# A change to a kernel

A Trainium2 kernel in raw Bass. Each change is traced through the code before it is run; then its result is given, and at the end why.

## The inputs

From the reference program:

~~~python
kernel_name = 'mk_seq_postln_d1_jaxref_r8_7f67aa'
~~~

The reference program's inputs, by name, type and shape:

~~~text
L0_attn_X: float32 [1, 1024, 256]
L0_attn_W_in: float32 [768, 256]
L0_attn_b_in: float32 [768]
L0_attn_W_out: float32 [256, 256]
L0_attn_b_out: float32 [256]
L0_ffn_gate_w: float32 [256, 8]
L0_ffn_fc1_w: float32 [8, 256, 256]
L0_ffn_fc1_b: float32 [8, 256]
L0_ffn_fc2_w: float32 [8, 256, 256]
L0_ffn_fc2_b: float32 [8, 256]
L0_ffn_alpha: float32 [8]
~~~

## The kernel

This version passes the check below. Parts that the changes do not touch are left out, as marked.

~~~python
from contextlib import ExitStack
import numpy as np
import concourse.bass as bass
from concourse import mybir
ALU = mybir.AluOpType
PE, DVE, SP = mybir.EngineType.PE, mybir.EngineType.DVE, mybir.EngineType.SP
BF16 = mybir.dt.bfloat16
I32 = mybir.dt.int32
ACT = mybir.ActivationFunctionType
AX_X = mybir.AxisListType.X
F32 = mybir.dt.float32
F32R = mybir.dt.float32r
P = 128
ROPE_THETA = 10000.0
LN_EPS = 1e-5
NORM_FLOOR = 1e-12
SLOT_TILES = 14
STEPS = 21
# ... lines 19 to 26 stand in the diff
                 columns, tables, expert_w, fc2_b, out, x1_rows, pair_rows):
    _, T, D = x_tok.shape
    S = T * P
    KD = D // P
    E = expert_w.shape[0]
# ... lines 32 to 35 left out
    TS = SLOT_TILES
    RT = ROUTED
    FIRST_ROUTED = T - RT
    assert (D, KD, NH, E, T) == (256, 2, 2, 8, 8)
    with ExitStack() as ctx:
        def sb(name, shape, dt=F32):
            return ctx.enter_context(nc.sbuf_tensor(name, shape, dt))
        def sem(name):
            return ctx.enter_context(nc.semaphore(name))
        ps = ctx.enter_context(nc.psum_tensor("ps", [P, 8, 512], F32))
# ... lines 46 to 53 left out
        ones = sb("ones", [P, P], F32R)
        rtok = sb("rtok", [P, 2, T, HALF])
        rT = sb("rT", [P, 2, S])
# ... lines 57 to 63 stand in the diff
        at = [0]
# ... lines 65 to 73 stand in the diff
        fT_hi = sb("fT_hi", [P, KD, S], F32R)
        fT_lo = sb("fT_lo", [P, KD, S], F32R)
        wkv_hi = sb("wkv_hi", [P, KD, 2 * D], F32R)
# ... lines 77 to 93 left out
        acc = sb("acc", [P, T, D])
# ... lines 95 to 107 left out
        sel = sb("sel", [P, 2, T, E])
        top = sb("top", [P, 2, T])
        which = sb("which", [P, 2, T])
        gap = sb("gap", [P, T])
        th = sb("th", [P, T])
        wt = sb("wt", [P, 2, T])
        alp_of = sb("alp_of", [P, 2 * RT])
        comb0 = sb("comb0", [P, E])
        comb0T = sb("comb0T", [E, P])
# ... lines 117 to 160 stand in the diff
        y0 = sb("y0", [P, 2, D])
        g = sb("g", [P, 2, KD, P])
        w1_now = rT[:].rearrange("p a (b k d) -> p (a b) k d", b=W1_SLOTS // 2, k=KD)
        x1T = early[:, 0:KD * S].rearrange("p (t k c) -> p t k c", t=T, k=KD)
# ... lines 165 to 172 left out
        l_wq, l_wout, l_brow, l_rtok, l_rT, l_cols, l_b2, l_b2_all, l_x, l_bo = (
            sem(f"l_{n}") for n in "wq wout brow rtok rT cols b2 b2_all x bo".split())
        l_wkv = [sem(f"l_wkv{k}") for k in range(KD)]
        l_xT = [sem(f"l_xT{c}") for c in range(4)]
        l_exp, l_tab = sem("l_exp"), sem("l_tab")
        l_pair = [sem(f"l_pair{t}") for t in range(T)]
        stored, x1_stored, scattered = sem("stored"), sem("x1_stored"), sem("scattered")
        x_in = [sem(f"x_in{i}") for i in range(TS)]
        wkv_hi_ok, wkv_lo_ok, xT_hi_ok, xT_lo_ok, wq_hi_ok, wq_lo_ok = (
            sem(n) for n in "wkv_hi_ok wkv_lo_ok xT_hi_ok xT_lo_ok wq_hi_ok wq_lo_ok".split())
        kv_mm, kv_ok, rot_parts, rot_ok, vs_ok, ksq_ok, knorm_ok, kfloor_ok, krec_ok = (
            sem(n) for n in "kv_mm kv_ok rot_parts rot_ok vs_ok ksq_ok knorm_ok kfloor_ok krec_ok".split())
        q_mm, q_raw_ok, qab_ok, q_other_ok, q_rot_ok, q_sum1_ok, q_hi_ok, q_rot_lo0_ok, q_rot_lo1_ok, q_pass_lo_ok = (
            sem(n) for n in "q_mm q_raw_ok qab_ok q_other_ok q_rot_ok q_sum1_ok q_hi_ok q_rot_lo0_ok q_rot_lo1_ok q_pass_lo_ok".split())
# ... lines 187 to 196 stand in the diff
        x0T_ok, comb0_ok, comb0T_mm, comb0T_ok, d_fc1_mm, d_g_ok, d_fc2_mm, d_y_ok, d_sum_ok, pool_sum_ok = (
            sem(n) for n in "x0T_ok comb0_ok comb0T_mm comb0T_ok d_fc1_mm d_g_ok d_fc2_mm d_y_ok d_sum_ok pool_sum_ok".split())
        sum2_ok, stats2_ok, mv2_ok, sd2_ok, rstd2_ok, shift2_ok, out_ok, out_dve_ok = (
            sem(n) for n in "sum2_ok stats2_ok mv2_ok sd2_ok rstd2_ok shift2_ok out_ok out_dve_ok".split())
# ... lines 201 to 204 left out
        def tile(t):
            return slice(t * P, (t + 1) * P)
# ... lines 207 to 209 left out
        def rotary_product(t0, t1, part, c):
            tiles = slice(t0, t1)
            return (pairs((rot_a, rot_b)[part][:, tiles, :])[:, :, c, :],
                    pairs(kv[:, tiles, 0:ROT])[:, :, c if part == 0 else 1 - c, :], rtok[:, part, tiles, :])
        def rotary_sum(t0, t1, c):
            tiles = slice(t0, t1)
            return (pairs(kv[:, tiles, 0:ROT])[:, :, c, :], pairs(rot_a[:, tiles, :])[:, :, c, :],
                    pairs(rot_b[:, tiles, :])[:, :, c, :])
        EVEN, ODD = slice(0, HALF), slice(HALF, ROT)
        Q_BANK = ((4, 5), (0, 1))
# ... lines 220 to 227 stand in the diff
            _, values = nc.values_load_multi_w_load_instructions(row[0:1, s0:s1], engines=[engine], min_val=0, max_val=most,
                                                                 skip_runtime_bounds_check_because=reason)
# ... lines 230 to 236 stand in the diff
        def two(bank, i):
            return ps[:, bank[i % 2], 0:D]
        block = ctx.enter_context(nc.Block())
        @block.sync
        def _(sp):
# ... lines 242 to 260 left out
            sp.dma_start(tab[:], tables).then_inc(l_tab, 16)
            for e in range(E):
                sp.dma_start(wres[:, :, e, :], expert_w[e]).then_inc(l_exp, 16)
            for j in range(T // 2):
                if j < T // 2 - 1:
                    sp.wait_ge(x1_ok, 2 * j + 2)
                else:
                    sp.wait_ge(x1_last_ok, 2)
# ... lines 269 to 276 stand in the diff
                             expert_w[bass.ds(experts[s], 1), :, 0:KD, :].rearrange("e p k d -> p (e k) d"))\
                  .then_inc(w1_in[s % W1_SLOTS], 16)
            sp.wait_ge(scattered, 16 * TS)
            for t in range(FIRST_ROUTED, T):
# ... lines 281 to 292 left out
        def _(pool):
            g_ = nc.gpsimd
            g_.memset(raw(ones[:]), 1.0).then_inc(ones_ok, 1)
            g_.memset(ident[:], 0.0).then_inc(ident0, 1)
# ... lines 297 to 302 stand in the diff
            pool.wait_ge(l_bo, 16)
            g_.tensor_copy(bo_parts[:], bo[:]).then_inc(bo_hi_ok, 1)
            pool.wait_ge(bo_hi_ok, 1)
            g_.tensor_tensor(bo_parts[OUT_LOW:OUT_LOW + 1, :], bo[OUT_LOW:OUT_LOW + 1, :],
                            raw(bo_parts[OUT_LOW:OUT_LOW + 1, :]), ALU.subtract).then_inc(bo_ok, 1)
            pool.wait_ge(bo_ok, 1)
            pool.wait_ge(l_rtok, 16)
            for i, (t0, t1) in enumerate(POOL_ROTATES):
                pool.wait_ge(kv_ok, t1)
                for c in range(2):
                    g_.tensor_tensor(*rotary_product(t0, t1, 0, c), ALU.mult)
                    g_.tensor_tensor(*rotary_product(t0, t1, 1, c), ALU.mult).then_inc(rot_parts, 1)
# ... lines 315 to 317 left out
                g_.tensor_tensor(*rotary_sum(t0, t1, 1), ALU.add).then_inc(rot_ok, 1)
# ... lines 319 to 322 left out
            g_.tensor_tensor(qb[EVEN, 1, :], qT[ODD, half(1)], rT[ODD, 1, half(1)], ALU.mult).then_inc(q_other_ok, 1)
            pool.wait_ge(q_other_ok, 1)
            pool.wait_ge(qab_ok, 5)
            g_.tensor_tensor(qT[:, half(1)], qa[:, 1, :], qb[:, 1, :], ALU.add).then_inc(q_sum1_ok, 1)
# ... lines 327 to 337 stand in the diff
                  .then_inc(x_in[i], 16)
            def scatter(i):
                pool.wait_ge(y_ok, i + E)
                g_.indirect_dma_start(out=pair_rows[:, :],
                                      out_offset=bass.IndirectOffsetOnAxis(ap=scatter_i[:, i:i + 1], axis=0),
                                      in_=y_acc[:, i * D:(i + 1) * D], in_offset=None)\
                  .then_inc(scattered, 16)
            def dense_add(n):
                pool.wait_ge(d_y_ok, n + 1)
                if n >= 1:
# ... lines 348 to 365 stand in the diff
                scatter(i)
            for n in range(DENSE_AHEAD + 1, E + 1):
                dense_add(n)
            for t in POOL_SUMS:
                pool.wait_ge(l_pair[t], 16)
                g_.tensor_tensor(acc[:, t, :], pair(t, 0), pair(t, 1), ALU.add).then_inc(pool_sum_ok, 1)
        @block.scalar
        def _(act):
# ... lines 374 to 410 left out
            def q_raw():
                act.wait_ge(q_mm, 3)
                a.activation(qT[:, half(1)], ps[:, Q_BANK[1][0], :], ACT.Identity,
                             bias=bq[:, 0:1]).then_inc(q_raw_ok, 1)
            def q_pass(n):
                act.wait_ge(q_mm, 2 * n + 2)
                a.activation(gT_hi[:, 1, half(n)], ps[:, Q_BANK[n][1], :], ACT.Identity,
                             bias=bq[:, 1:2]).then_inc(q_hi_ok, 1)
# ... lines 419 to 432 left out
            def root(j):
                act.wait_ge(mv_ok, 2 * j + 2)
                a.activation(sd[:, 2 * j:2 * j + 2], mv[:, 2 * j:2 * j + 2, 1], ACT.Sqrt,
                             bias=eps[:]).then_inc(sd_ok, 1)
# ... lines 437 to 441 left out
            def normalise(j, src, dst, shifts, done):
                act.wait_ge(shifts, j + 1)
                for t in (2 * j, 2 * j + 1):
                    a.activation(dst[:, t, :], src[:, t, :], ACT.Identity, scale=rstd[:, t:t + 1],
                                 bias=shift[:, t:t + 1]).then_inc(done, 1)
# ... lines 447 to 454 left out
            root(3)
            x1_across(4)
# ... lines 457 to 464 stand in the diff
                    act.wait_ge(d_fc2_mm, e - 1 if e <= DENSE_AHEAD + 1 else e)
                for m in range(KD):
                    a.activation(g0[:, e % 2, m, :], two(H_BANK, e)[:, tile(m)], ACT.Gelu,
                                 bias=b1[:, e, m:m + 1]).then_inc(d_g_ok, 1)
            def dense_out(n):
# ... lines 470 to 473 left out
                a.activation(y0[:, n % 2, :], two(Y_BANK, n), ACT.Copy,
                             scale=1.0 if n == DENSE_AHEAD else comb0[:, e:e + 1]).then_inc(d_y_ok, 1)
            def gelu(s):
                act.wait_ge(fc1_mm, s + 1)
                if s >= 2:
# ... lines 479 to 490 stand in the diff
            a.copy(comb0T[:], ps[0:E, COMB_BANK, 0:P]).then_inc(comb0T_ok, 1)
# ... lines 492 to 502 stand in the diff
                    residual(s + 1)
            for e in range(DENSE_AHEAD, E):
# ... lines 505 to 507 left out
            def root2(j):
                act.wait_ge(mv2_ok, 2 * j + 2)
                a.activation(sd[:, 2 * j:2 * j + 2], mv[:, 2 * j:2 * j + 2, 1], ACT.Sqrt,
                             bias=eps[:]).then_inc(sd2_ok, 1)
            def normalise2(j):
                act.wait_ge(shift2_ok, j + 1)
                for t in (2 * j, 2 * j + 1):
                    a.activation(z[:, t, :], acc[:, t, :], ACT.Identity, scale=rstd[:, t:t + 1],
                                 bias=shift[:, t:t + 1]).then_inc(out_ok, 1)
# ... lines 517 to 524 left out
        def _(dve):
# ... lines 526 to 639 left out
            def normalise_last(src, dst, roots, recs, done):
# ... lines 641 to 643 left out
                for t in (T - 2, T - 1):
                    v.tensor_scalar(dst[:, t, :], src[:, t, :], mv[:, t, 0:1], rstd[:, t:t + 1],
                                    ALU.subtract, ALU.mult).then_inc(done, 1)
# ... lines 647 to 649 left out
            steps = [0]
            def step(ins):
                steps[0] += 1
                ins.then_inc(route, 1)
                dve.wait_ge(route, steps[0])
            def per_tile(ap):
                return ap.unsqueeze(2).to_broadcast([P, T, E])
# ... lines 657 to 667 stand in the diff
                step(v.tensor_tensor(sel[:, k, :, :], order_b, per_tile(which[:, k, :]), ALU.is_equal))
            largest(0, lg)
            step(v.scalar_tensor_tensor(out=lg2[:], in0=sel[:, 0, :, :], scalar=MASKED, in1=lg,
                                        op0=ALU.mult, op1=ALU.add))
# ... lines 672 to 788 stand in the diff
                dve.wait_ge(fc2_mm, s + 1)
                at_expert = nc.s_assert_within(s * D - offs[s], 0, (E - 1) * D,
                                               skip_runtime_bounds_check_because="a step's expert is the step less its tile")
                v.tensor_tensor(y_plus[:, s % 2, :], two(Y_BANK, s), b2_all[:, bass.ds(at_expert, D)],
                                ALU.add).then_inc(y_read, 1)
                dve.wait_ge(y_read, s + 1)
                dve.wait_ge(acc0_ok, min(s + 1, TS))
# ... lines 796 to 798 left out
                v.scalar_tensor_tensor(out=part, in0=y_plus[:, s % 2, :], scalar=w_step[:, s:s + 1], in1=part,
                                       op0=ALU.mult, op1=ALU.add).then_inc(y_ok, 1)
# ... lines 801 to 838 left out
        def _(pe):
            def product(dst, terms, opened=False):
                for k, (lh, ll, rh, rl) in enumerate(terms):
                    nc.tensor.matmul(dst, lh, rh, start=k == 0 and not opened, stop=False)
                    nc.tensor.matmul(dst, lh, rl, start=False, stop=False)
                    last = nc.tensor.matmul(dst, ll, rh, start=False, stop=k == len(terms) - 1)
# ... lines 845 to 898 left out
            def gate(t):
# ... lines 900 to 904 left out
                for k in range(KD):
                    last = nc.tensor.matmul(ps[:, LG_BANK, t * E:(t + 1) * E], x1T[:, t, k, :], gw[:, k, :],
# ... lines 907 to 943 left out
            def dense_fc1(e):
                if e >= 2:
                    pe.wait_ge(d_g_ok, 2 * e - 2)
                for m in range(KD):
                    for k in range(KD):
                        last = nc.tensor.matmul(two(H_BANK, e)[:, tile(m)], wres[:, k, e, tile(m)], x0T[:, k, :],
                                                start=k == 0, stop=k == KD - 1)
                last.then_inc(d_fc1_mm, 1)
            def dense_fc2(n):
                if n >= 2:
                    pe.wait_ge(d_y_ok, n - 1)
                if n == DENSE_AHEAD:
                    pe.wait_ge(comb0T_ok, 1)
                    nc.tensor.matmul(two(Y_BANK, n), comb0T[:], b2[:], start=True, stop=True).then_inc(d_fc2_mm, 1)
                    return
                e = dense_expert(n)
                pe.wait_ge(d_g_ok, 2 * e + 2)
                for k in range(KD):
                    last = nc.tensor.matmul(two(Y_BANK, n), g0[:, e % 2, k, :], wres[:, KD + k, e, :],
                                            start=k == 0, stop=k == KD - 1)
                last.then_inc(d_fc2_mm, 1)
            flat = chosen[:].rearrange("p t e -> p (t e)")
            def places():
                pe.wait_ge(earlier_ok, 1)
                pe.wait_ge(all_ones_ok, 2)
# ... lines 969 to 986 stand in the diff
            pe.wait_ge(z_ok, T)
            dense_fc1(0)
            dense_fc1(1)
            dense_fc2(0)
            places()
            dense_fc1(2)
            pe.wait_ge(comb0_ok, 1)
            nc.tensor.transpose(ps[0:E, COMB_BANK, 0:P], comb0[:], ident[:]).then_inc(comb0T_mm, 1)
            dense_fc2(1)
# ... lines 996 to 1013 stand in the diff
                    pe.wait_ge(xs_ok, i - 1)
                for k in range(KD):
                    last = nc.tensor.transpose(two(XS_BANK, i)[:, tile(k)], xg(i)[:, tile(k)], ident[:])
                last.then_inc(xs_mm, 1)
            def weights(blk, s):
                return wres[:, blk, :, :].rearrange("p e d -> p (e d)")[:, bass.ds(e_off[s], D)]
            def fc1(s):
                pe.wait_ge(xs_ok, min(s + 1, TS))
                pe.wait_ge(w1_in[s % W1_SLOTS], 16 * (s // W1_SLOTS + 1))
                if s >= 2:
                    pe.wait_ge(g_ok, 2 * s - 2)
# ... lines 1025 to 1029 left out
                for m in range(KD):
                    for k in range(KD):
                        last = nc.tensor.matmul(two(H_BANK, s)[:, tile(m)], w1_now[:, s % W1_SLOTS, k, tile(m)], x[:, tile(k)],
                                                start=k == 0, stop=k == KD - 1)
                last.then_inc(fc1_mm, 1)
            def fc2(s):
                pe.wait_ge(g_ok, 2 * s + 2)
                if s >= 2:
                    pe.wait_ge(y_read, s - 1)
                else:
                    pe.wait_ge(d_y_ok, DENSE_AHEAD + 1)
                for k in range(KD):
                    last = nc.tensor.matmul(two(Y_BANK, s), g[:, s % 2, k, :], weights(KD + k, s),
                                            start=k == 0, stop=k == KD - 1)
# ... lines 1044 to 1055 stand in the diff
                if s + 2 < TS:
                    x_across(s + 2)
                if s >= 1:
                    fc2(s - 1)
            pe.wait_ge(g_ok, 2 * STEPS)
            pe.wait_ge(y_read, STEPS)
# ... lines 1062 to 1064 left out
def kernel(**inputs):
# ... lines 1066 to 1069 left out
    S, D = x.shape
    T, KD, ROT = S // P, D // P, D // 2
# ... lines 1072 to 1085 left out
    E = a["ffn_gate_w"].shape[1]
    experts = np.concatenate([a["ffn_fc1_w"].reshape(E, KD, P, D), a["ffn_fc2_w"].reshape(E, KD, P, D)],
                             axis=1).transpose(0, 2, 1, 3)
    columns = np.concatenate([
        blocks(b_in[:D, None]).reshape(P, -1),
        blocks(a["ffn_gate_w"]).reshape(P, -1),
        a["ffn_fc1_b"].reshape(E, KD, P).transpose(2, 0, 1).reshape(P, -1),
# ... lines 1093 to 1111 stand in the diff
        "x_t": blocks(x.T),
        "w_kv_t": blocks(w_in[D:].T),
        "w_q_t": blocks(w_in[:D].T),
# ... lines 1115 to 1136 left out
~~~

## The check

Each version is built for the chip and then run in the instruction-level simulator with its race detector on. The run must end, and the outputs must be finite and agree with the reference within bounds. A version can fail by a data race, a semaphore race, a deadlock, NaN or inf, wrong values, a read of memory that it has not written, or a refusal by the build. The simulator fills memory that was never written with NaN and refuses most reads of bytes that still belong to an earlier tile.

## Change 1, to the kernel above

~~~diff
--- before.py
+++ after.py
@@ -19,8 +19,9 @@
 W1_SLOTS = 4
 ROUTED = 7
 DENSE_BEHIND = 1
-GATHERED_FIRST = 4
+GATHERED_FIRST = 3
 OUT_LOW = 32
+HOT_GROUPS = ((0, 8), (8, 14))
 MASKED = -3.0e38
 WARM_LOADS = 11
 def layer_kernel(nc, x_tok, x_t, w_kv_t, w_q_t, w_out_t, b_rows, b_out, rope_tok, rope_t,
@@ -57,7 +58,8 @@
         cols = sb("cols", [P, columns.shape[1]])
         bq = cols[:, 0:KD]
         gw = cols[:, KD:KD + KD * E].rearrange("p (k e) -> p k e", k=KD)
-        b1 = cols[:, KD + KD * E:KD + 2 * KD * E].rearrange("p (e k) -> p e k", k=KD)
+        b1_flat = cols[:, KD + KD * E:KD + 2 * KD * E]
+        b1 = b1_flat.rearrange("p (e k) -> p e k", k=KD)
         alp = cols[:, KD + 2 * KD * E:KD + 2 * KD * E + E]
         order = cols[:, KD + 2 * KD * E + E:KD + 2 * KD * E + 2 * E]
         tab = sb("tab", [P, tables.shape[1]])
@@ -65,9 +67,8 @@
         def table(n):
             at[0] += n
             return tab[:, at[0] - n:at[0]]
-        before_me, lane, tile_start, tile_no, choice_no = table(P), table(P), table(TS), table(2 * RT), table(2 * RT)
         base_mask = table(E * E).rearrange("p (e f) -> p e f", e=E)
-        own_lane, step_no, expert_no = table(1), table(STEPS), table(E)
+        step_end = table(STEPS * (E - 1)).rearrange("p (s e) -> p s e", s=STEPS)
         wres = sb("wres", [P, 4, E, D])
         b2 = sb("b2", [E, D])
         b2_all = sb("b2_all", [P, E * D])
@@ -117,44 +118,40 @@
         earlier = sb("earlier", [P, P], BF16)
         all_ones = sb("all_ones", [P, P], BF16)
         chosen = sb("chosen", [P, RT + 1, E], BF16)
+        chosen_sum = sb("chosen_sum", [P, E])
         base_part = sb("base_part", [P, E, E])
-        base = sb("base", [P, E])
-        place = sb("place", [P, RT, E])
+        base = sb("base", [P, E], BF16)
         place_of = sb("place_of", [P, 2 * RT, E])
         slot_i = sb("slot_i", [P, 2 * RT], I32)
         lane_i = sb("lane_i", [P, 2 * RT], I32)
-        lane_of = sb("lane_of", [P, 2 * RT])
-        tile_of = sb("tile_of", [P, 2 * RT])
-        tile_hot = sb("tile_hot", [P, 2 * RT, TS])
-        lane_hot = sb("lane_hot", [P, 2 * RT, P], BF16)
-        ids = sb("ids", [P, 2 * RT, 3], BF16)
+        lane_of = sb("lane_of", [P, 2 * RT], BF16)
+        tile_of = sb("tile_of", [P, 2 * RT], BF16)
+        step_of = sb("step_of", [P, 2 * RT], BF16)
+        lane_key = sb("lane_key", [P, P, HOT_GROUPS[0][1]], BF16)
+        tile_key = sb("tile_key", [P, TS, 2 * RT], BF16)
+        step_key = sb("step_key", [P, STEPS, 2 * RT], BF16)
+        tile_hot = sb("tile_hot", [P, TS, 2 * RT], BF16)
+        step_hot = sb("step_hot", [P, STEPS, 2 * RT], BF16)
+        lane_hot = [sb(f"lane_hot{n}", [P, P, i1 - i0], BF16) for n, (i0, i1) in enumerate(HOT_GROUPS)]
+        ids = sb("ids", [P, 2, 2 * RT], BF16)
+        tile_id = sb("tile_id", [P, 2, TS, 2 * RT], BF16)
+        alp_sel = sb("alp_sel", [P, 2 * RT, E])
         w_of = sb("w_of", [P, 2 * RT])
         w_rest = sb("w_rest", [P, 2, 2 * RT])
-        w_parts = sb("w_parts", [P, 2 * RT, 3], BF16)
-        tile_id = sb("tile_id", [P, 2 * RT, 3, TS], BF16)
-        tile_w = sb("tile_w", [P, 2 * RT, 3, TS], BF16)
+        w_parts = sb("w_parts", [P, 3, 2 * RT], BF16)
+        step_w = sb("step_w", [P, 3, STEPS, 2 * RT], BF16)
         scatter_i = sb("scatter_i", [P, TS], I32)
-        slot_lane = sb("slot_lane", [P, TS])
         gather_i = sb("gather_i", [P, TS], I32)
+        choice_i = sb("choice_i", [P, TS], I32)
         first = sb("first", [P, TS])
-        w_slot = sb("w_slot", [P, 2, TS])
-        start_i = sb("start_i", [P, E], I32)
-        start_s = sb("start_s", [P, E], I32)
-        start = sb("start", [P, E])
         passed = sb("passed", [P, STEPS, E - 1])
         eps_s = sb("eps_s", [P, STEPS])
         w_off = sb("w_off", [P, STEPS], I32)
         e_no = sb("e_no", [P, STEPS], I32)
-        tau_s = sb("tau_s", [P, STEPS])
+        b_off = sb("b_off", [P, STEPS], I32)
         y_off = sb("y_off", [P, STEPS], I32)
-        pos_s = sb("pos_s", [P, STEPS])
-        own_e = sb("own_e", [P, STEPS])
-        mask_s = sb("mask_s", [P, STEPS])
-        tau_hot = sb("tau_hot", [P, STEPS, TS])
+        step_at = sb("step_at", [P, STEPS])
         w_step = sb("w_step", [P, STEPS])
-        eps_hot = sb("eps_hot", [P, STEPS, E])
-        b1_part = sb("b1_part", [P, STEPS, KD, E])
-        b1_step = sb("b1_step", [P, STEPS, KD])
         y_plus = sb("y_plus", [P, 2, D])
         x0T = sb("x0T", [P, KD, P])
         g0 = sb("g0", [P, 2, KD, P])
@@ -187,10 +184,10 @@
         a_mm, acol_ok, wo_hi_ok, wo_lo_ok = (sem(n) for n in "a_mm acol_ok wo_hi_ok wo_lo_ok".split())
         o_mm, ones_ok, bo_hi_ok, bo_ok, z_ok, stats_ok, mv_ok, sd_ok, rstd_ok, shift_ok, x1_ok, x1_last_ok, x1T_mm, x1T_ok, x1T_odd_ok = (
             sem(n) for n in "o_mm ones_ok bo_hi_ok bo_ok z_ok stats_ok mv_ok sd_ok rstd_ok shift_ok x1_ok x1_last_ok x1T_mm x1T_ok x1T_odd_ok".split())
-        ident0, ident_ok, const_ok, all_ones_ok, earlier_ok, ids_ok = (
-            sem(n) for n in "ident0 ident_ok const_ok all_ones_ok earlier_ok ids_ok".split())
-        lg_mm, route, gap_ok, th_ok, chosen_ok, pos_mm, tile_id_ok, hot_ok, inv_mm, idx_ok, scatter_ok, tile_w_ok, w_mm, first_ok, plan, w_off_ok, y_off_ok, w_side, b1_ok, w_step_ok, e_no_ok = (
-            sem(n) for n in "lg_mm route gap_ok th_ok chosen_ok pos_mm tile_id_ok hot_ok inv_mm idx_ok scatter_ok tile_w_ok w_mm first_ok plan w_off_ok y_off_ok w_side b1_ok w_step_ok e_no_ok".split())
+        ident0, ident_ok, const_ok, all_ones_ok, earlier_ok = (
+            sem(n) for n in "ident0 ident_ok const_ok all_ones_ok earlier_ok".split())
+        lg_mm, route, gap_ok, th_ok, wt_ok, alp_sel_ok, alp_of_ok, chosen_ok, base_ok, pos_mm, keys_ok, tile_id_ok, hot_ok, inv_mm, idx_ok, scatter_ok, w_parts_ok, step_w_ok, w_mm, first_ok, w_off_ok, y_off_ok, w_side, b_off_ok, w_step_ok, e_no_ok = (
+            sem(n) for n in "lg_mm route gap_ok th_ok wt_ok alp_sel_ok alp_of_ok chosen_ok base_ok pos_mm keys_ok tile_id_ok hot_ok inv_mm idx_ok scatter_ok w_parts_ok step_w_ok w_mm first_ok w_off_ok y_off_ok w_side b_off_ok w_step_ok e_no_ok".split())
         xs_mm, xs_ok, fc1_mm, g_ok, fc2_mm, acc0_ok, y_read, y_ok = (
             sem(n) for n in "xs_mm xs_ok fc1_mm g_ok fc2_mm acc0_ok y_read y_ok".split())
         w1_in = [sem(f"w1_in{i}") for i in range(W1_SLOTS)]
@@ -220,8 +217,8 @@
         X1T_BANK = (2, 3, 0, 2, 3, 0, 2, 3)
         LG_BANK, POS_BANK, INV_BANK = 1, 4, 1
         COMB_BANK = 2
-        INV_AT, W_AT = 128, 128
-        W_BANK = POS_BANK
+        INV_AT, W_AT = 128, 256
+        W_BANK = INV_BANK
         def x1T_before(t):
             return (t + 1) // 2, t // 2
         def loaded(engine, row, most, reason, s0=0, s1=STEPS):
@@ -230,7 +227,6 @@
             return list(values)
         XS_BANK, H_BANK, Y_BANK = (0, 2), (3, 6), (5, 7)
         POOL_SUMS = (2, 4, 6)
-        HOT_GROUPS = ((0, 4), (4, 8), (8, 12), (12, 14))
         DENSE_AHEAD = E - DENSE_BEHIND
         def dense_expert(n):
             return n if n < DENSE_AHEAD else n - 1
@@ -269,8 +265,10 @@
                 sp.dma_start(x1_rows.rearrange("(p t) d -> p t d", t=T)[:, 2 * j:2 * j + 2, :],
                              x1[:, 2 * j:2 * j + 2, :]).then_inc(x1_stored, 16)
             sp.wait_ge(e_no_ok, 1)
-            experts = loaded(SP, e_no, E - 1, "counts of E - 1 comparisons")
+            experts = loaded(SP, e_no, E - 1, "counts of E - 1 comparisons", 0, W1_SLOTS)
             for s in range(STEPS):
+                if s == W1_SLOTS:
+                    experts += loaded(SP, e_no, E - 1, "counts of E - 1 comparisons", W1_SLOTS, STEPS)
                 if s >= W1_SLOTS:
                     sp.wait_ge(fc1_mm, s - W1_SLOTS + 1)
                 sp.dma_start(w1_now[:, s % W1_SLOTS, :, :],
@@ -297,6 +295,21 @@
             g_.memset(eps[:], LN_EPS).then_inc(const_ok, 1)
             g_.memset(all_ones[:], 1.0).then_inc(all_ones_ok, 1)
             g_.memset(chosen[:, RT, :], 0.0).then_inc(all_ones_ok, 1)
+            g_.iota(lane_key[:], pattern=[[1, P], [0, HOT_GROUPS[0][1]]], base=0, channel_multiplier=0,
+                    allow_small_or_imprecise_dtypes=True).then_inc(keys_ok, 1)
+            g_.iota(tile_key[:], pattern=[[P, TS], [0, 2 * RT]], base=0, channel_multiplier=0,
+                    allow_small_or_imprecise_dtypes=True).then_inc(keys_ok, 1)
+            g_.iota(step_key[:], pattern=[[1, STEPS], [0, 2 * RT]], base=-E, channel_multiplier=0,
+                    allow_small_or_imprecise_dtypes=True).then_inc(keys_ok, 1)
+            g_.iota(ids[:, 0, :], pattern=[[0, 2 * RT]], base=0, channel_multiplier=2 * T,
+                    allow_small_or_imprecise_dtypes=True).then_inc(keys_ok, 1)
+            g_.iota(ids[:, 1, :].rearrange("p (k t) -> p k t", k=2), pattern=[[1, 2], [2, RT]], base=2 * FIRST_ROUTED,
+                    channel_multiplier=0, allow_small_or_imprecise_dtypes=True).then_inc(keys_ok, 1)
+            g_.iota(step_at[:], pattern=[[D, STEPS]], base=0, channel_multiplier=0,
+                    allow_small_or_imprecise_dtypes=True).then_inc(keys_ok, 1)
+            pool.wait_ge(all_ones_ok, 1)
+            g_.affine_select(out=earlier[:], in_=all_ones[:], compare_op=ALU.is_gt, fill=0.0, base=0,
+                            pattern=[[1, P]], channel_multiplier=-1).then_inc(earlier_ok, 1)
             pool.wait_ge(ident0, 1)
             g_.affine_select(out=ident[:], in_=ident[:], compare_op=ALU.not_equal, fill=1.0, base=0,
                             pattern=[[-1, P]], channel_multiplier=1).then_inc(ident_ok, 1)
@@ -327,11 +340,6 @@
             pool.wait_ge(q_hi_ok, 4)
             g_.tensor_tensor(gT_lo[:, 0, half(1)], qT[:, half(1)], raw(gT_hi[:, 0, half(1)]),
                             ALU.subtract).then_inc(q_rot_lo1_ok, 1)
-            pool.wait_ge(l_tab, 16)
-            g_.tensor_copy(earlier[:], before_me).then_inc(earlier_ok, 1)
-            g_.tensor_copy(ids[:, :, 0], own_lane.to_broadcast([P, 2 * RT])).then_inc(ids_ok, 1)
-            g_.tensor_copy(ids[:, :, 1], tile_no).then_inc(ids_ok, 1)
-            g_.tensor_copy(ids[:, :, 2], choice_no).then_inc(ids_ok, 1)
             def gather(i):
                 g_.indirect_dma_start(out=xg(i), out_offset=None, in_=x1_rows[:, :],
                                       in_offset=bass.IndirectOffsetOnAxis(ap=gather_i[:, i:i + 1], axis=0))\
@@ -348,18 +356,39 @@
                     pool.wait_ge(d_sum_ok, n)
                 g_.tensor_tensor(acc[:, 0, :], x1[:, 0, :] if n == 0 else acc[:, 0, :], y0[:, n % 2, :],
                                  ALU.add).then_inc(d_sum_ok, 1)
+            sides = [0]
+            def w_side_of(ins):
+                sides[0] += 1
+                ins.then_inc(w_side, 1)
+                pool.wait_ge(w_side, sides[0])
+            routed = slice(FIRST_ROUTED, T)
+            pool.wait_ge(l_cols, 16)
+            pool.wait_ge(chosen_ok, 1)
+            g_.tensor_tensor(alp_sel[:].rearrange("p (k t) e -> p k t e", k=2), sel[:, :, routed, :],
+                             alp.unsqueeze(1).unsqueeze(1).to_broadcast([P, 2, RT, E]), ALU.mult).then_inc(alp_sel_ok, 1)
+            pool.wait_ge(wt_ok, 1)
+            pool.wait_ge(alp_of_ok, 1)
+            w_side_of(g_.tensor_tensor(w_of[:].rearrange("p (k t) -> p k t", k=2), wt[:, :, routed],
+                                       alp_of[:].rearrange("p (k t) -> p k t", k=2), ALU.mult))
+            w_side_of(g_.tensor_copy(w_parts[:, 0, :], w_of[:]))
+            w_side_of(g_.tensor_tensor(w_rest[:, 0, :], w_of[:], w_parts[:, 0, :], ALU.subtract))
+            w_side_of(g_.tensor_copy(w_parts[:, 1, :], w_rest[:, 0, :]))
+            w_side_of(g_.tensor_tensor(w_rest[:, 1, :], w_rest[:, 0, :], w_parts[:, 1, :], ALU.subtract))
+            g_.tensor_copy(w_parts[:, 2, :], w_rest[:, 1, :]).then_inc(w_parts_ok, 1)
             pool.wait_ge(x1_ok, 1)
-            for n in range(4):
-                dense_add(n)
-            pool.wait_ge(ids_ok, 3)
+            dense_add(0)
+            dense_add(1)
             pool.wait_ge(x1_stored, 16 * (T // 2))
             pool.wait_ge(idx_ok, 1)
             for i in range(GATHERED_FIRST):
                 gather(i)
-            for n in range(4, DENSE_AHEAD + 1):
-                dense_add(n)
+                if i >= 1:
+                    dense_add(i + 1)
             for i in range(GATHERED_FIRST, TS):
-                pool.wait_ge(xs_ok, i - GATHERED_FIRST + 2)
+                if i < DENSE_AHEAD:
+                    dense_add(i + 1)
+                if i >= GATHERED_FIRST + 2:
+                    pool.wait_ge(xs_ok, i - GATHERED_FIRST)
                 gather(i)
             pool.wait_ge(scatter_ok, 1)
             for i in range(TS):
@@ -457,8 +486,6 @@
             a.copy(x0T[:], x1T[:, 0, :, :]).then_inc(x0T_ok, 1)
             x1_across(6)
             a.activation(table_unused[:, 0:1], eps[:], ACT.Gelu)
-            act.wait_ge(gap_ok, 1)
-            a.activation(th[:], gap[:], ACT.Tanh, scale=0.5).then_inc(th_ok, 1)
             def dense_gelu(e):
                 act.wait_ge(d_fc1_mm, e + 1)
                 if e >= 2:
@@ -479,12 +506,14 @@
                     act.wait_ge(fc2_mm, s - 1)
                 for m in range(KD):
                     a.activation(g[:, s % 2, m, :], two(H_BANK, s)[:, tile(m)], ACT.Gelu,
-                                 bias=b1_step[:, s, m:m + 1]).then_inc(g_ok, 1)
+                                 bias=b1_flat[:, m:m + KD * (E - 1) + 1][:, bass.ds(b1_at[s], 1)]).then_inc(g_ok, 1)
             def residual(i):
                 act.wait_ge(x_in[i], 16)
                 a.activation(y_acc[:, i * D:(i + 1) * D], xg(i), ACT.Copy, scale=first[:, i:i + 1]).then_inc(acc0_ok, 1)
             dense_gelu(0)
             dense_gelu(1)
+            act.wait_ge(gap_ok, 1)
+            a.activation(th[:], gap[:], ACT.Tanh, scale=0.5).then_inc(th_ok, 1)
             act.wait_ge(comb0_ok, 1)
             dense_out(0)
             act.wait_ge(comb0T_mm, 1)
@@ -492,11 +521,12 @@
             for e in range(2, DENSE_AHEAD):
                 dense_gelu(e)
                 dense_out(e - 1)
+            act.wait_ge(b_off_ok, 1)
+            b1_at = loaded(mybir.EngineType.Activation, b_off, KD * (E - 1), "counts of E - 1 comparisons")
             dense_out(DENSE_AHEAD - 1)
             dense_out(DENSE_AHEAD)
             act.wait_ge(first_ok, 1)
             residual(0)
-            act.wait_ge(b1_ok, 1)
             for s in range(STEPS):
                 gelu(s)
                 if s + 1 < TS:
@@ -657,11 +687,13 @@
             routed = slice(FIRST_ROUTED, T)
             order_b = order.unsqueeze(1).to_broadcast([P, T, E])
             lg = ps[:, LG_BANK, 0:T * E].rearrange("p (t e) -> p t e", t=T)
-            pos = ps[:, POS_BANK, 0:RT * E].rearrange("p (t e) -> p t e", t=RT)
-            count = ps[:, POS_BANK, RT * E:(RT + 1) * E]
+            place = ps[:, POS_BANK, 0:RT * E]
+            begins = ps[:, POS_BANK, RT * E + 1:(RT + 1) * E]
             dve.wait_ge(lg_mm, T)
             def largest(k, src):
                 step(v.reduce_max(top[:, k, :], src, axis=AX_X))
+                if k == 1:
+                    v.tensor_tensor(gap[:], top[:, 0, :], top[:, 1, :], ALU.subtract).then_inc(gap_ok, 1)
                 step(v.tensor_tensor(hit[:], src, per_tile(top[:, k, :]), ALU.is_equal))
                 step(v.tensor_tensor(hit[:], hit[:], order_b, ALU.mult))
                 step(v.reduce_max(which[:, k, :], hit[:], axis=AX_X))
@@ -672,117 +704,72 @@
             largest(1, lg2[:])
             dve.wait_ge(all_ones_ok, 2)
             v.tensor_tensor(chosen[:, 0:RT, :], sel[:, 0, routed, :], sel[:, 1, routed, :], ALU.add).then_inc(chosen_ok, 1)
-            v.tensor_tensor(gap[:], top[:, 0, :], top[:, 1, :], ALU.subtract).then_inc(gap_ok, 1)
+            step(v.tensor_reduce(chosen_sum[:], sel[:, :, routed, :].rearrange("p k t e -> p e k t"),
+                                 axis=mybir.AxisListType.XY, op=ALU.add))
+            dve.wait_ge(l_tab, 16)
+            step(v.tensor_tensor(base_part[:], chosen_sum[:].unsqueeze(1).to_broadcast([P, E, E]), base_mask, ALU.mult))
+            with nc.allow_low_precision(reason="a token's counts stay below 15, exact in bfloat16"):
+                v.reduce_sum(base[:], base_part[:], axis=AX_X).then_inc(base_ok, 1)
             dve.wait_ge(th_ok, 1)
             v.tensor_scalar(wt[:, 0, :], th[:], 0.5, 0.5, ALU.mult, ALU.add)
-            step(v.tensor_scalar(wt[:, 1, :], th[:], -0.5, 0.5, ALU.mult, ALU.add))
+            v.tensor_scalar(wt[:, 1, :], th[:], -0.5, 0.5, ALU.mult, ALU.add).then_inc(wt_ok, 1)
+            dve.wait_ge(wt_ok, 1)
             step(v.tensor_scalar(comb0[:], sel[:, 0, 0, :], wt[:, 0, 0:1], None, ALU.mult))
             step(v.scalar_tensor_tensor(out=comb0[:], in0=sel[:, 1, 0, :], scalar=wt[:, 1, 0:1], in1=comb0[:],
                                         op0=ALU.mult, op1=ALU.add))
             v.tensor_tensor(comb0[:], comb0[:], alp, ALU.mult).then_inc(comb0_ok, 1)
-            dve.wait_ge(l_tab, 16)
+            dve.wait_ge(alp_sel_ok, 1)
+            v.reduce_sum(alp_of[:], alp_sel[:], axis=AX_X).then_inc(alp_of_ok, 1)
             dve.wait_ge(pos_mm, 1)
-            step(v.tensor_tensor(base_part[:], count.unsqueeze(1).to_broadcast([P, E, E]), base_mask, ALU.mult))
-            step(v.reduce_sum(base[:], base_part[:], axis=AX_X))
-            step(v.tensor_tensor(place[:], pos, base[:].unsqueeze(1).to_broadcast([P, RT, E]), ALU.add))
             step(v.tensor_tensor(place_of[:].rearrange("p (k t) e -> p k (t e)", k=2),
                                  sel[:, :, routed, :].rearrange("p k t e -> p k (t e)"),
-                                 place[:].rearrange("p t e -> p (t e)").unsqueeze(1).to_broadcast([P, 2, RT * E]),
-                                 ALU.mult))
-            step(v.reduce_sum(lane_of[:], place_of[:], axis=AX_X))
-            step(v.tensor_copy(slot_i[:], lane_of[:]))
+                                 place.unsqueeze(1).to_broadcast([P, 2, RT * E]), ALU.mult))
+            with nc.allow_low_precision(reason="a whole number below 2^11 and zeros"):
+                step(v.reduce_sum(slot_i[:], place_of[:], axis=AX_X))
             step(v.tensor_scalar(lane_i[:], slot_i[:], P - 1, None, ALU.bitwise_and))
             v.tensor_copy(lane_of[:], lane_i[:])
             step(v.tensor_tensor(tile_of[:], slot_i[:], lane_i[:], ALU.subtract))
-            wide = [P, 2 * RT, TS]
-            step(v.tensor_tensor(tile_hot[:], tile_start.unsqueeze(1).to_broadcast(wide),
-                                 tile_of[:].unsqueeze(2).to_broadcast(wide), ALU.is_equal))
-            dve.wait_ge(ids_ok, 3)
-            for i0, i1 in HOT_GROUPS:
+            dve.wait_ge(keys_ok, 6)
+            step(v.tensor_tensor(tile_hot[:], tile_key[:], tile_of[:].unsqueeze(1).to_broadcast([P, TS, 2 * RT]), ALU.is_equal))
+            v.tensor_tensor(tile_id[:], tile_hot[:].unsqueeze(1).to_broadcast([P, 2, TS, 2 * RT]),
+                            ids[:].unsqueeze(2).to_broadcast([P, 2, TS, 2 * RT]), ALU.mult).then_inc(tile_id_ok, 1)
+            for hot, (i0, i1) in zip(lane_hot, HOT_GROUPS):
                 n = i1 - i0
-                v.tensor_tensor(tile_id[:, i0:i1, :, :], tile_hot[:, i0:i1, :].unsqueeze(2).to_broadcast([P, n, 3, TS]),
-                                ids[:, i0:i1, :].unsqueeze(3).to_broadcast([P, n, 3, TS]), ALU.mult).then_inc(tile_id_ok, 1)
-                v.tensor_tensor(lane_hot[:, i0:i1, :], lane.unsqueeze(1).to_broadcast([P, n, P]),
-                                lane_of[:, i0:i1].unsqueeze(2).to_broadcast([P, n, P]),
+                v.tensor_tensor(hot[:], lane_key[:, :, 0:n], lane_of[:, i0:i1].unsqueeze(1).to_broadcast([P, P, n]),
                                 ALU.is_equal).then_inc(hot_ok, 1)
-            step(v.tensor_tensor(place_of[:].rearrange("p (k t) e -> p k t e", k=2), sel[:, :, routed, :],
-                                 alp.unsqueeze(1).unsqueeze(1).to_broadcast([P, 2, RT, E]), ALU.mult))
-            v.reduce_sum(alp_of[:], place_of[:], axis=AX_X).then_inc(w_side, 1)
+            step(v.scalar_tensor_tensor(out=step_of[:].rearrange("p (k t) -> p k t", k=2),
+                                        in0=tile_of[:].rearrange("p (k t) -> p k t", k=2), scalar=1.0 / P,
+                                        in1=which[:, :, routed], op0=ALU.mult, op1=ALU.subtract))
+            step(v.tensor_tensor(step_hot[:], step_key[:], step_of[:].unsqueeze(1).to_broadcast([P, STEPS, 2 * RT]), ALU.is_equal))
             dve.wait_ge(inv_mm, 1)
-            lane_ps, tile_ps, choice_ps = (ps[:, INV_BANK, INV_AT + c * TS:INV_AT + (c + 1) * TS] for c in range(3))
-            v.tensor_scalar(slot_lane[:], lane_ps, float(T), None, ALU.mult).then_inc(route, 1)
-            steps[0] += 1
-            dve.wait_ge(route, steps[0])
-            v.tensor_tensor(gather_i[:], slot_lane[:], tile_ps, ALU.add).then_inc(idx_ok, 1)
-            planned = [0]
-            def plan_step(ins):
-                planned[0] += 1
-                ins.then_inc(plan, 1)
-                dve.wait_ge(plan, planned[0])
-            def by_expert(ap):
-                return ap.unsqueeze(2).to_broadcast([P, STEPS, E - 1])
-            plan_step(v.tensor_scalar(start_i[:], base[:], float(TS * P - 1), None, ALU.min))
-            plan_step(v.tensor_scalar(start_s[:], start_i[:], 7, None, ALU.logical_shift_right))
-            plan_step(v.tensor_copy(start[:], start_s[:]))
-            plan_step(v.tensor_tensor(start[:], start[:], expert_no, ALU.add))
-            plan_step(v.tensor_tensor(passed[:], by_expert(step_no),
-                                      start[:, 1:E].unsqueeze(1).to_broadcast([P, STEPS, E - 1]), ALU.is_ge))
-            plan_step(v.reduce_sum(eps_s[:], passed[:], axis=AX_X))
+            with nc.allow_low_precision(reason="whole numbers below 2^11"):
+                v.reduce_sum(scatter_i[:], ps[:, INV_BANK, INV_AT:INV_AT + 2 * TS].rearrange("p (c j) -> p j c", c=2),
+                             axis=AX_X).then_inc(scatter_ok, 1)
+            dve.wait_ge(scatter_ok, 1)
+            v.tensor_scalar(gather_i[:], scatter_i[:], 1, None, ALU.logical_shift_right).then_inc(idx_ok, 1)
+            dve.wait_ge(w_parts_ok, 1)
+            v.tensor_tensor(step_w[:], step_hot[:].unsqueeze(1).to_broadcast([P, 3, STEPS, 2 * RT]),
+                            w_parts[:].unsqueeze(2).to_broadcast([P, 3, STEPS, 2 * RT]), ALU.mult).then_inc(step_w_ok, 1)
+            step(v.tensor_tensor(passed[:], step_end, begins.unsqueeze(1).to_broadcast([P, STEPS, E - 1]), ALU.is_gt))
+            step(v.reduce_sum(eps_s[:], passed[:], axis=AX_X))
             v.tensor_copy(e_no[:], eps_s[:]).then_inc(e_no_ok, 1)
             v.tensor_scalar(w_off[:], eps_s[:], float(D), None, ALU.mult).then_inc(w_off_ok, 1)
-            plan_step(v.tensor_tensor(tau_s[:], step_no, eps_s[:], ALU.subtract))
-            v.tensor_scalar(y_off[:], tau_s[:], float(D), None, ALU.mult).then_inc(y_off_ok, 1)
-            v.tensor_scalar(first[:], choice_ps, -1.0, 1.0, ALU.mult, ALU.add).then_inc(first_ok, 1)
-            dve.wait_ge(idx_ok, 1)
-            v.scalar_tensor_tensor(out=scatter_i[:], in0=gather_i[:], scalar=2.0, in1=choice_ps,
-                                   op0=ALU.mult, op1=ALU.add).then_inc(scatter_ok, 1)
-            sides = [1]
-            def w_step_of(ins):
-                sides[0] += 1
-                ins.then_inc(w_side, 1)
-                dve.wait_ge(w_side, sides[0])
-            dve.wait_ge(w_side, 1)
-            w_step_of(v.tensor_tensor(w_of[:].rearrange("p (k t) -> p k t", k=2), wt[:, :, routed],
-                                      alp_of[:].rearrange("p (k t) -> p k t", k=2), ALU.mult))
-            w_step_of(v.tensor_copy(w_parts[:, :, 0], w_of[:]))
-            w_step_of(v.tensor_tensor(w_rest[:, 0, :], w_of[:], w_parts[:, :, 0], ALU.subtract))
-            w_step_of(v.tensor_copy(w_parts[:, :, 1], w_rest[:, 0, :]))
-            w_step_of(v.tensor_tensor(w_rest[:, 1, :], w_rest[:, 0, :], w_parts[:, :, 1], ALU.subtract))
-            w_step_of(v.tensor_copy(w_parts[:, :, 2], w_rest[:, 1, :]))
-            v.tensor_tensor(tile_w[:], tile_hot[:].unsqueeze(2).to_broadcast([P, 2 * RT, 3, TS]),
-                            w_parts[:].unsqueeze(3).to_broadcast([P, 2 * RT, 3, TS]), ALU.mult).then_inc(tile_w_ok, 1)
+            v.tensor_scalar(b_off[:], eps_s[:], float(KD), None, ALU.mult).then_inc(b_off_ok, 1)
+            v.scalar_tensor_tensor(out=y_off[:], in0=eps_s[:], scalar=float(-D), in1=step_at[:],
+                                   op0=ALU.mult, op1=ALU.add).then_inc(y_off_ok, 1)
+            step(v.tensor_scalar(choice_i[:], scatter_i[:], 1, None, ALU.bitwise_and))
+            v.tensor_scalar(first[:], choice_i[:], -1.0, 1.0, ALU.mult, ALU.add).then_inc(first_ok, 1)
             def x_evict(i):
                 dve.wait_ge(xs_mm, i + 1)
                 v.tensor_copy(xs[:, i * D:(i + 1) * D], two(XS_BANK, i)).then_inc(xs_ok, 1)
-            x_evict(0)
-            plan_step(v.tensor_tensor(eps_hot[:], eps_s[:].unsqueeze(2).to_broadcast([P, STEPS, E]),
-                                      expert_no.unsqueeze(1).to_broadcast([P, STEPS, E]), ALU.is_equal))
-            plan_step(v.tensor_tensor(b1_part[:], eps_hot[:].unsqueeze(2).to_broadcast([P, STEPS, KD, E]),
-                                      b1.rearrange("p e k -> p k e").unsqueeze(1).to_broadcast([P, STEPS, KD, E]),
-                                      ALU.mult))
-            v.reduce_sum(b1_step[:], b1_part[:], axis=AX_X).then_inc(b1_ok, 1)
-            x_evict(1)
-            dve.wait_ge(w_mm, 1)
-            w_high, w_mid, w_low = (ps[:, W_BANK, W_AT + c * TS:W_AT + (c + 1) * TS] for c in range(3))
-            plan_step(v.tensor_copy(w_slot[:, 0, :], w_high))
-            plan_step(v.tensor_tensor(w_slot[:, 1, :], w_slot[:, 0, :], w_mid, ALU.add))
-            plan_step(v.tensor_tensor(w_slot[:, 0, :], w_slot[:, 1, :], w_low, ALU.add))
-            plan_step(v.scalar_tensor_tensor(out=pos_s[:], in0=tau_s[:], scalar=float(P), in1=own_lane.to_broadcast([P, STEPS]),
-                                             op0=ALU.mult, op1=ALU.add))
-            plan_step(v.tensor_tensor(passed[:], by_expert(pos_s[:]),
-                                      base[:, 1:E].unsqueeze(1).to_broadcast([P, STEPS, E - 1]), ALU.is_ge))
-            plan_step(v.reduce_sum(own_e[:], passed[:], axis=AX_X))
-            plan_step(v.tensor_tensor(mask_s[:], own_e[:], eps_s[:], ALU.is_equal))
-            plan_step(v.scalar_tensor_tensor(out=tau_hot[:], in0=tile_start.unsqueeze(1).to_broadcast([P, STEPS, TS]),
-                                             scalar=1.0 / P, in1=tau_s[:].unsqueeze(2).to_broadcast([P, STEPS, TS]),
-                                             op0=ALU.mult, op1=ALU.is_equal))
-            plan_step(v.tensor_tensor(tau_hot[:], tau_hot[:], w_slot[:, 0, :].unsqueeze(1).to_broadcast([P, STEPS, TS]),
-                                      ALU.mult))
-            plan_step(v.reduce_sum(w_step[:], tau_hot[:], axis=AX_X))
-            v.tensor_tensor(w_step[:], w_step[:], mask_s[:], ALU.mult).then_inc(w_step_ok, 1)
-            x_evict(2)
             dve.wait_ge(y_off_ok, 1)
             offs = loaded(DVE, y_off, (TS - 1) * D, "step less counts of experts begun, capped at the last tile")
+            dve.wait_ge(w_mm, 1)
+            v.reduce_sum(w_step[:], ps[:, W_BANK, W_AT:W_AT + 3 * STEPS].rearrange("p (c s) -> p s c", c=3),
+                         axis=AX_X).then_inc(w_step_ok, 1)
+            x_evict(0)
+            x_evict(1)
+            x_evict(2)
             dve.wait_ge(w_step_ok, 1)
             dve.wait_ge(l_b2_all, 16)
             def y_add(s):
@@ -969,18 +956,30 @@
                 pe.wait_ge(z_ok, T)
                 pe.wait_ge(chosen_ok, 1)
                 nc.tensor.matmul(ps[:, POS_BANK, 0:(RT + 1) * E], earlier[:], flat, start=True, stop=False)
-                for back in range(1, RT + 1):
-                    last = nc.tensor.matmul(ps[:, POS_BANK, back * E:(RT + 1) * E], all_ones[:], flat[:, 0:(RT + 1 - back) * E],
-                                            start=False, stop=back == RT)
-                last.then_inc(pos_mm, 1)
+                for back in range(1, RT):
+                    nc.tensor.matmul(ps[:, POS_BANK, back * E:RT * E], all_ones[:], flat[:, 0:(RT - back) * E],
+                                     start=False, stop=False)
+                pe.wait_ge(base_ok, 1)
+                nc.tensor.matmul(ps[:, POS_BANK, 0:(RT + 1) * E].rearrange("p (t e) -> p t e", e=E), all_ones[:],
+                                 base[:].unsqueeze(1).to_broadcast([P, RT + 1, E]), start=False, stop=True).then_inc(pos_mm, 1)
+            def pair_lane(i):
+                group = 0 if i < HOT_GROUPS[0][1] else 1
+                return lane_hot[group][:, :, i - HOT_GROUPS[group][0]]
             def inverted(group):
-                pe.wait_ge(tile_id_ok, group + 1)
+                pe.wait_ge(tile_id_ok, 1)
                 pe.wait_ge(hot_ok, group + 1)
                 for i in range(*HOT_GROUPS[group]):
-                    last = nc.tensor.matmul(ps[:, INV_BANK, INV_AT:INV_AT + 3 * TS], lane_hot[:, i, :],
-                                            tile_id[:, i, :, :].rearrange("p a j -> p (a j)"),
+                    last = nc.tensor.matmul(ps[:, INV_BANK, INV_AT:INV_AT + 2 * TS], pair_lane(i),
+                                            tile_id[:, :, :, i].rearrange("p c j -> p (c j)"),
                                             start=i == 0, stop=i == 2 * RT - 1)
                 return last
+            def step_weights():
+                pe.wait_ge(step_w_ok, 1)
+                for i in range(2 * RT):
+                    last = nc.tensor.matmul(ps[:, W_BANK, W_AT:W_AT + 3 * STEPS], pair_lane(i),
+                                            step_w[:, :, :, i].rearrange("p c s -> p (c s)"),
+                                            start=i == 0, stop=i == 2 * RT - 1)
+                last.then_inc(w_mm, 1)
             pe.wait_ge(l_exp, 16 * E)
             pe.wait_ge(l_b2, 16)
             pe.wait_ge(x0T_ok, 1)
@@ -996,18 +995,18 @@
             dense_fc1(3)
             dense_fc2(2)
             inverted(0)
-            inverted(1)
+            inverted(1).then_inc(inv_mm, 1)
             dense_fc1(4)
-            inverted(2)
-            inverted(3).then_inc(inv_mm, 1)
             dense_fc2(3)
-            for e in range(5, DENSE_AHEAD):
-                dense_fc1(e)
-                dense_fc2(e - 1)
-            dense_fc2(DENSE_AHEAD - 1)
-            dense_fc2(DENSE_AHEAD)
+            step_weights()
+            dense_fc1(5)
+            dense_fc2(4)
             pe.wait_ge(w_off_ok, 1)
             e_off = loaded(PE, w_off, (E - 1) * D, "counts of E - 1 comparisons")
+            dense_fc1(6)
+            dense_fc2(5)
+            dense_fc2(6)
+            dense_fc2(DENSE_AHEAD)
             def x_across(i):
                 pe.wait_ge(x_in[i], 16)
                 if i >= 2:
@@ -1044,12 +1043,6 @@
                 last.then_inc(fc2_mm, 1)
             x_across(0)
             x_across(1)
-            pe.wait_ge(tile_w_ok, 1)
-            for i in range(2 * RT):
-                last = nc.tensor.matmul(ps[:, W_BANK, W_AT:W_AT + 3 * TS], lane_hot[:, i, :],
-                                        tile_w[:, i, :, :].rearrange("p a j -> p (a j)"),
-                                        start=i == 0, stop=i == 2 * RT - 1)
-            last.then_inc(w_mm, 1)
             for s in range(STEPS + 1):
                 if s < STEPS:
                     fc1(s)
@@ -1093,19 +1086,13 @@
         np.broadcast_to(a["ffn_alpha"], (P, E)),
         np.broadcast_to(np.arange(E, 0, -1, dtype=np.float32), (P, E)),
     ], axis=1)
-    lanes, tiles = np.arange(P, dtype=np.float32), np.arange(T, dtype=np.float32)
+    steps, later = np.arange(STEPS, dtype=np.float32), np.arange(1, E, dtype=np.float32)
+    on = steps[:, None] - later[None, :] + 1
     def everywhere(row):
         return np.broadcast_to(np.asarray(row, dtype=np.float32).reshape(-1), (P, np.size(row)))
     tables = np.concatenate([
-        (lanes[:, None] < lanes[None, :]).astype(np.float32),
-        everywhere(lanes),
-        everywhere(np.arange(SLOT_TILES) * P),
-        everywhere(np.tile(tiles[T - ROUTED:], 2)),
-        everywhere(np.repeat(np.arange(2), ROUTED)),
         everywhere(np.arange(E)[None, :] < np.arange(E)[:, None]),
-        lanes[:, None],
-        everywhere(np.arange(STEPS)),
-        everywhere(np.arange(E)),
+        everywhere(np.where(on >= SLOT_TILES, 2 * S + 1, P * on)),
     ], axis=1)
     arrays = {
         "x_tok": x.reshape(T, P, D).transpose(1, 0, 2),
~~~

### Trace

1. The hunks, in order.
   - Constants: `GATHERED_FIRST` goes 4 to 3. `HOT_GROUPS` becomes two groups, (0, 8) and (8, 14).
   - `b1_flat` is split from `b1`. `tab` now holds `base_mask` (64 columns) and `step_end` (147).
   - Buffers: new `chosen_sum`, key tables, `step_of`, `step_hot`, `step_w`, `alp_sel`, `choice_i`, `b_off` and `step_at`. `base`, `lane_of`, `tile_of` and `tile_hot` become bf16. The per-step bias and mask buffers go.
   - Semaphores: new `wt_ok`, `alp_sel_ok`, `alp_of_ok`, `base_ok`, `keys_ok`, `w_parts_ok`, `step_w_ok` and `b_off_ok`. `ids_ok`, `tile_w_ok`, `plan` and `b1_ok` go.
   - PSUM: the weight sums move from bank 4 to bank 1 at column 256.
   - SP loads expert numbers in two parts.
   - Pool gets six iotas, `affine_select`, the alpha product, the weight split and a new gather/add order.
   - ACT: `th` moves after two gelus, and the bias is read at a register offset.
   - DVE: planning is rewritten.
   - PE: `places`, `inverted`, `step_weights` and their positions change.
   - Host: the tables are rebuilt.

2. Space. Added bytes per partition: `lane_key` 2048, `tile_key` 392, `step_key` 588, `step_hot` 588, `alp_sel` 448, `step_w` over `tile_w` 588. Removed: `b1_part` 1344, `tau_hot` 1176, `eps_hot` 672, `tile_hot` 392, `tile_id` 392, `place` 224, `b1_step` 168 and about 700 in `tab`. The total does not grow.

3. Does `place` still hold the slot? `earlier` keeps 1 where `i - p > 0`, the old `before_me`. Block t gets `earlier`×chosen[t], then `all_ones`×chosen[t-back] for back 1..6. Widths are `(RT - back) * E` on both sides: 48 for back=1, 8 for back=6. The last matmul adds the partition sum of `base`, where `base[p,e]` sums `chosen_sum[p,f]` over f<e. This is at most 14, exact in bf16. Block 7 of `chosen` is memset to zero and the shortened loop skips it, so `begins` is exactly the base of experts 1..7. The first matmul has `start=True` over all 64 columns, so the later ones accumulate as the Trainium skill's PSUM page describes.

4. Inverse tables. `ids[:,0]` is 16p, at most 2032, and `ids[:,1]` is 2t+k, from 2 to 15; both are exact in bf16. The sum 16p+2t+k becomes `scatter_i`. Shifted right by 1 it is 8p+t, the `(p t)` row of `x1_rows`, and its low bit is the choice. The 1792 pairs fill all 14*128 slots. `tile_key` tops out at 1664, which is 13*128, and `lane_key` at 127. The grouping `p c j -> p (c j)` on `tile_id[:, :, :, i]` has strides 196 and 14 with 14 elements, so it merges. `step_w` has 294 = 21*14 and merges too.

5. Step numbers. `which` is E-e, so `step_of` = tile+e-8 and `step_key` = s-8: a match means s = tile+e. Could two (tile, e) pairs with one sum share a lane? Slots are sorted by expert, so a larger tile never has a smaller expert. `passed` is 128(s-e+1) > begins, the same as s >= floor(begins/128)+e. The cap at `on >= 14` gives 2049, above 1792. Hand values: s=0, e=1 gives 0 > begins, false. s=20, e=7 has on=14 and is true. `y_off` = 256(s-eps) and the bias offset is 2*eps. The values agree with the old formulas.

6. Bank 1 holds the logits, the inverse and the weight sums. Does the second `start=True` endanger the inverse? It clears bits, not data. `step_weights` waits for `step_w_ok`, which DVE increments after `dve.wait_ge(scatter_ok, 1)`, so the read of the inverse has completed. The logits are last read before `tile_id_ok`. DVE reads the weights only after `w_mm`. `begins` in bank 4 is read late, but later PE work shown uses banks 0, 2, 3, 5, 6 and 7. No collision follows.

7. New handoffs. `keys_ok` has six increments and the wait is for 6. All six iotas precede it on Pool, and they cover `ids` and `step_at`. `pool.wait_ge(all_ones_ok, 1)` has two possible increments, both from Pool, the first being the `all_ones` memset. Each Q7 core takes instructions in order, so the second cannot complete first. `alp_sel` is read after `alp_sel_ok`. `wt[:,0,:]` has no increment of its own, but the next DVE write carries `wt_ok` on the strict FIFO queue. The Pool split waits after every dependent operation, and `w_parts_ok` closes it.

8. Deadlock, first trips. PE `dense_fc2(0)` needs d_g_ok 2 from `dense_gelu(0)`. `places` needs `chosen_ok` and `base_ok`, neither of which waits on `th`. ACT `th` comes after `dense_gelu(1)`, whose fc1 PE has already issued. `comb0_ok` follows. `pos_mm` does not depend on Pool. DVE waits for `alp_sel_ok`, and Pool needs only `chosen_ok` and the columns for it.
   Pool's split needs `wt_ok` and `alp_of_ok`, both issued by DVE without waiting on a dense add. `step_weights` comes after `dense_fc2(3)`, which needs d_y_ok 2 and d_g_ok 8. Pool has done adds 0 and 1 before `idx_ok`, so the early output buffers turn over.

9. Middle and end. `idx_ok` needs only `inverted(1)`, which precedes `dense_fc1(4)`. Pool then runs gather 0, gather 1, add 2, gather 2, add 3. The next loop runs add 4, gather 3 up to i=6 with add 7, so all of 0..7 occur once. At i=5 the wait is xs_ok 2. PE reaches `x_across(1)` after `dense_fc2(7)`, which needs d_y_ok 6. The add before that wait is add 6 and needs d_y_ok 7, from `dense_out(6)`. `fc2(0)` needs d_y_ok 8, and adds up to 6 are issued before any xs wait. At i=13 the wait is xs_ok 10. DVE now evicts after `w_mm`, which PE has signalled before `x_across(0)`. No cycle is found. The internal waits of `dense_out` are left out.

10. Do the looser gather waits overwrite a live `xg` region? The printed gathers never waited for `residual(i)`, which also reads `xg(i)`. That points to separate regions per slot, not a ring. The definition of `xg` is left out, so aliasing with other dead buffers cannot be checked.

11. Operands. `place` and `begins` are each the only PSUM input of their DVE instruction. Pool touches SBUF only. The integer and bf16 reductions `slot_i`, `scatter_i` and `base` sit inside `allow_low_precision`. `lane_hot[:, :, i]` is a stationary operand of step 8 or 6, inside the one-row rule. The ACT bias slices 15 columns from m and adds an offset of at most 14, inside the 16 columns. The `(e k)` layout on the host matches. The Trainium skill allows a per-partition pointer bias but does not say whether its address may come from a register. `b_off_ok` orders the load.

12. Weighing. Values, waits and banks close. What stays open is the register-addressed bias (a build refusal) and, less so, the unseen `xg` placement. The riskiest new access is the weight accumulation into bank 1 beside the inverse, closed by `pe.wait_ge(step_w_ok, 1)` behind `dve.wait_ge(scatter_ok, 1)`. The forecast is a pass.

Verdict before the run: it passes the check (chance of passing: 82 in 100).

### Result

The version passed the check. It also gave the right result on a Trainium2 chip.

## Why change 1 passed

A near version failed with a data race:

~~~text
RaceCondition: Single-core race (core 0)
READ(acc) without proper synchronization with prior op WRITE(acc) which is Pool instruction #61, but this READ is only synchronized with Pool instructions through #59.
Prior Instruction I-378 :  PL TensorTensor wait:S[d_sum_ok]>=3 out=[dt.float32@acc_set:[[2048, 128], [1, 256]]] in=[dt.float32@acc_set:[[2048, 128], [1, 256]], dt.float32@y0_set+256:[[512, 128], [1, 256]]] op=AluOpType.add  update:S[d_sum_ok]++1
[cut]
~~~

From that version to this one:

~~~diff
--- before.py
+++ after.py
@@ -386,6 +386,6 @@
                     dense_add(i + 1)
             for i in range(GATHERED_FIRST, TS):
-                if i <= DENSE_AHEAD:
-                    dense_add(i)
+                if i < DENSE_AHEAD:
+                    dense_add(i + 1)
                 if i >= GATHERED_FIRST + 2:
                     pool.wait_ge(xs_ok, i - GATHERED_FIRST)
~~~

The place most easily broken is the chain of Pool adds into `acc[:, 0, :]`. `dense_add(n)` for n >= 1 waits for `d_sum_ok` at n, which proves the previous add complete only if every n is issued once and in order.

Adds 0 and 1 come first, and the first gather loop issues 2 and 3. With `DENSE_AHEAD` = 7, `if i < DENSE_AHEAD:` and `dense_add(i + 1)` give 4 to 7 for i = 3 to 6. `for n in range(DENSE_AHEAD + 1, E + 1)` adds 8.

The near version had `if i <= DENSE_AHEAD:` with `dense_add(i)`, so i = 3 issued add 3 a second time. Its wait for 3 was already met by adds 0 to 2, and nothing made it wait for the first add 3. The message names as prior write a Pool add with `wait:S[d_sum_ok]>=3` and `y0_set+256`, which is the first add 3. The later read is cut and is likely the repeat. "Pool instruction #61" against "through #59" fits one gather between adds 2 and 3.

The deciding rule comes from code and message: in a chain where every add increments the counted semaphore, as here with `d_sum_ok`, the counted wait orders an add behind its predecessor only when its target includes that predecessor's increment. The repeat would also count one expert's output twice; that value result was not run.

The trace in hindsight. The forecast was right. Step 9 decided it: it ran the adds and found "all of 0..7 occur once". It did not quote the `d_sum_ok` wait that makes this matter.

Step 6 is false in "uses banks 0, 2, 3, 5, 6 and 7": `step_weights` also writes bank 1; bank 4 is still free. Step 8 is false in "`pos_mm` does not depend on Pool": `places` waits for `earlier_ok` and `all_ones_ok`, which Pool increments, though early in its queue, so no cycle follows. Step 9 is false in "idx_ok needs only inverted(1)": DVE's queue first passes waits such as `th_ok`, `alp_sel_ok` and `keys_ok`, partly traced in step 8.

Step 10 guessed at the left-out `xg`, and steps 8 and 9 rested on the left-out lines of `dense_out`. The result settles the register-addressed bias of step 11, on the chip too, and shows no fault from the `xg` placement.

To carry over. When a chain of counted-semaphore operations is split over several loops, list every index issued across the loop boundaries and check that each occurs once and in order, since a repeated index waits for a count already reached.
